# First version of a fused layernorm, Mamba-style selective scan and gated FFN block in raw Bass, with per-engine hardware loops and hand-placed semaphores

A Trainium2 kernel in raw Bass, reviewed for correctness before it was run.

## The reference

~~~python
import numpy as np
import jax
import jax.numpy as jnp
def _softmax(x, axis=-1):
    return jax.nn.softmax(x, axis=axis)
def _gelu(x):
    return jax.nn.gelu(x, approximate=True)
def _silu(x):
    return jax.nn.silu(x)
def _sigmoid(x):
    return jax.nn.sigmoid(x)
def _layernorm(x, axis=-1, eps=1e-05):
    m = jnp.mean(x, axis=axis, keepdims=True)
    v = jnp.var(x, axis=axis, keepdims=True)
    return (x - m) / jnp.sqrt(v + eps)
def _scatter_add(tgt, idx, src, axis=0):
    return tgt.at[idx].add(src)
def _segment_sum(src, seg, n):
    return jax.ops.segment_sum(src, seg, n)
kernel_name = 'mk_prb_d1_jaxref_r8_7f5ccd'
def setup_inputs(seed: int=0):
    np.random.seed(seed)
    _w = jnp.asarray
    def _L0_attn_setup():
        import jax, jax.numpy as jnp
        import numpy as np
        H = 512
        D = 1024
        N = 16
        K = 4
        R = 32
        BATCH = 1
        L = 256
        EPS = 1e-06
        def _rmsnorm(x, w):
            return x * jax.lax.rsqrt(jnp.mean(x * x, axis=-1, keepdims=True) + EPS) * w
        key = jax.random.key(seed)
        ks = jax.random.split(key, 10)
        s = 0.02
        return {'hidden_states': jax.random.normal(ks[0], (BATCH, L, H), jnp.float32), 'W_in': jax.random.normal(ks[1], (2 * D, H), jnp.float32) * s, 'conv_w': jax.random.normal(ks[2], (D, K), jnp.float32) * s, 'conv_b': jax.random.normal(ks[3], (D,), jnp.float32) * s, 'Wx': jax.random.normal(ks[4], (R + 2 * N, D), jnp.float32) * s, 'dt_ln_w': jnp.ones((R,), jnp.float32), 'b_ln_w': jnp.ones((N,), jnp.float32), 'c_ln_w': jnp.ones((N,), jnp.float32), 'Wdt': jax.random.normal(ks[5], (D, R), jnp.float32) * s, 'dt_bias': jax.random.normal(ks[6], (D,), jnp.float32) * s, 'A': -jnp.exp(jax.random.normal(ks[7], (D, N), jnp.float32) * 0.5), 'D_param': jnp.ones((D,), jnp.float32), 'W_out': jax.random.normal(ks[8], (H, D), jnp.float32) * s}
    _L0_attn_in = _L0_attn_setup()
    def _L0_ffn_setup():
        import jax, jax.numpy as jnp
        import numpy as np
        HD, M = (512, 1792)
        key = jax.random.key(seed)
        k_x, k_g, k_u, k_d = jax.random.split(key, 4)
        scale = 1.0 / np.sqrt(HD)
        x = jax.random.normal(k_x, (4, 256, HD), dtype=jnp.float16)
        W_gate = jax.random.normal(k_g, (M, HD), dtype=jnp.float16) * jnp.float16(scale)
        W_up = jax.random.normal(k_u, (M, HD), dtype=jnp.float16) * jnp.float16(scale)
        W_down = jax.random.normal(k_d, (HD, M), dtype=jnp.float16) * jnp.float16(1.0 / np.sqrt(M))
        return {'x': x, 'W_gate': W_gate, 'W_up': W_up, 'W_down': W_down}
    _L0_ffn_in = _L0_ffn_setup()
    _d = {'L0_attn_hidden_states': _L0_attn_in['hidden_states'], 'L0_attn_W_in': _L0_attn_in['W_in'], 'L0_attn_conv_w': _L0_attn_in['conv_w'], 'L0_attn_conv_b': _L0_attn_in['conv_b'], 'L0_attn_Wx': _L0_attn_in['Wx'], 'L0_attn_dt_ln_w': _L0_attn_in['dt_ln_w'], 'L0_attn_b_ln_w': _L0_attn_in['b_ln_w'], 'L0_attn_c_ln_w': _L0_attn_in['c_ln_w'], 'L0_attn_Wdt': _L0_attn_in['Wdt'], 'L0_attn_dt_bias': _L0_attn_in['dt_bias'], 'L0_attn_A': _L0_attn_in['A'], 'L0_attn_D_param': _L0_attn_in['D_param'], 'L0_attn_W_out': _L0_attn_in['W_out'], 'L0_ffn_W_gate': _L0_ffn_in['W_gate'], 'L0_ffn_W_up': _L0_ffn_in['W_up'], 'L0_ffn_W_down': _L0_ffn_in['W_down']}
    _x0 = _d['L0_attn_hidden_states']
    _d['L0_attn_hidden_states'] = jax.random.normal(jax.random.fold_in(jax.random.key(seed), 1), (2, 1024, 512), dtype=_x0.dtype)
    del _x0
    return _d
def reference(L0_attn_hidden_states, L0_attn_W_in, L0_attn_conv_w, L0_attn_conv_b, L0_attn_Wx, L0_attn_dt_ln_w, L0_attn_b_ln_w, L0_attn_c_ln_w, L0_attn_Wdt, L0_attn_dt_bias, L0_attn_A, L0_attn_D_param, L0_attn_W_out, L0_ffn_W_gate, L0_ffn_W_up, L0_ffn_W_down):
    def _L0_attn_ref(hidden_states, W_in, conv_w, conv_b, Wx, dt_ln_w, b_ln_w, c_ln_w, Wdt, dt_bias, A, D_param, W_out):
        import jax, jax.numpy as jnp
        import numpy as np
        H = 512
        D = 1024
        N = 16
        K = 4
        R = 32
        BATCH = 1
        L = 256
        EPS = 1e-06
        def _rmsnorm(x, w):
            return x * jax.lax.rsqrt(jnp.mean(x * x, axis=-1, keepdims=True) + EPS) * w
        proj = hidden_states @ W_in.T
        u, gate = jnp.split(proj, 2, axis=-1)
        x = jnp.transpose(u, (0, 2, 1))
        x = jax.lax.conv_general_dilated(x, conv_w[:, None, :], window_strides=(1,), padding=[(K - 1, 0)], dimension_numbers=('NCH', 'OIH', 'NCH'), feature_group_count=D)
        u = jax.nn.silu(jnp.transpose(x, (0, 2, 1)) + conv_b)
        ssm_p = u @ Wx.T
        dt, Bm, Cm = jnp.split(ssm_p, [R, R + N], axis=-1)
        dt = _rmsnorm(dt, dt_ln_w)
        Bm = _rmsnorm(Bm, b_ln_w)
        Cm = _rmsnorm(Cm, c_ln_w)
        delta = jax.nn.softplus(dt @ Wdt.T + dt_bias)
        def step(state, xs):
            d_t, B_t, C_t, u_t = xs
            dA = jnp.exp(d_t[..., None] * A)
            state = dA * state + (d_t * u_t)[..., None] * B_t[:, None, :]
            y_t = jnp.einsum('bdn,bn->bd', state, C_t)
            return (state, y_t)
        init = jnp.zeros((hidden_states.shape[0], D, N), hidden_states.dtype)
        xs = (jnp.swapaxes(delta, 0, 1), jnp.swapaxes(Bm, 0, 1), jnp.swapaxes(Cm, 0, 1), jnp.swapaxes(u, 0, 1))
        _, ys = jax.lax.scan(step, init, xs)
        y = jnp.swapaxes(ys, 0, 1) + u * D_param
        y = y * jax.nn.silu(gate)
        return y @ W_out.T
    def _L0_ffn_ref(x, W_gate, W_up, W_down):
        import jax, jax.numpy as jnp
        import numpy as np
        HD, M = (512, 1792)
        gate = jnp.einsum('bsh,mh->bsm', x, W_gate)
        up = jnp.einsum('bsh,mh->bsm', x, W_up)
        h = jax.nn.silu(gate) * up
        out = jnp.einsum('bsm,hm->bsh', h, W_down)
        return out
    x = L0_attn_hidden_states
    xn = _layernorm(x, axis=-1)
    x = x + _L0_attn_ref(xn, L0_attn_W_in, L0_attn_conv_w, L0_attn_conv_b, L0_attn_Wx, L0_attn_dt_ln_w, L0_attn_b_ln_w, L0_attn_c_ln_w, L0_attn_Wdt, L0_attn_dt_bias, L0_attn_A, L0_attn_D_param, L0_attn_W_out) + _L0_ffn_ref(xn, L0_ffn_W_gate, L0_ffn_W_up, L0_ffn_W_down)
    return x
_drawn_inputs = setup_inputs
def setup_inputs(seed=0):
    import zlib
    import numpy as np
    out = dict(_drawn_inputs(seed))
    spreads = {'L0_attn_dt_ln_w': (1.0, 0.6),
     'L0_attn_b_ln_w': (1.0, 0.6),
     'L0_attn_c_ln_w': (1.0, 0.6),
     'L0_attn_D_param': (1.0, 0.6)}
    factors = {'L0_attn_W_in': 6.037,
     'L0_attn_conv_w': 6.165,
     'L0_attn_conv_b': 5.093,
     'L0_attn_Wx': 5.766,
     'L0_attn_Wdt': 8.0,
     'L0_attn_dt_bias': 8.0,
     'L0_attn_A': 8.0,
     'L0_attn_W_out': 5.241,
     'L0_ffn_W_gate': 3.441,
     'L0_ffn_W_up': 3.234,
     'L0_ffn_W_down': 3.234}
    for name, (base, spread) in spreads.items():
        noise = np.random.default_rng([zlib.crc32(name.encode()), seed]).standard_normal(out[name].shape)
        drawn = base * np.exp(spread * noise) if base else spread * noise
        out[name] = jnp.asarray(drawn.astype(out[name].dtype))
    for name, factor in factors.items():
        out[name] = (out[name] * factor).astype(out[name].dtype)
    return out
~~~

## The kernel

A first version; none has passed the check yet.

The kernel computes x + SSM(LN(x)) + FFN(LN(x)) for two batches, in four chunks of 512 tokens, each engine running its own nested `Fori` loops. The in-projection, causal conv, RMS norms and softplus come first. Then 16 state indices are scanned one by one with `tensor_tensor_scan`, and 28 FFN tile units per chunk are interleaved into the first 14 steps to fill the tensor engine. Precision is kept by hi/lo splits in fp16 and fp32r. Large buffers (`h`, `b`, `yT`) double as scratch, and cumulative semaphores with initial credits order the whole.

~~~python
from contextlib import ExitStack
import concourse.bass as bass
from concourse import mybir
F32 = mybir.dt.float32
F32R = mybir.dt.float32r
F16 = mybir.dt.float16
ALU = mybir.AluOpType
ACT = mybir.ActivationFunctionType
AX = mybir.AxisListType
P = 128
BATCH, SEQ, H = 2, 1024, 512
D, N, TAPS, R = 1024, 16, 4, 32
M = 1792
T = 512
HALVES = SEQ // T
CHUNKS = BATCH * HALVES
TT = T // P
HT = H // P
DT = D // P
MT = M // P
G = 2
GQ = DT // G
S = 2
ST = T // S
SB = ST // P
W = 2
K = MT // W
LN_EPS, RMS_EPS = 1e-5, 1e-6
SSM = R + 2 * N
def build(nc, x, w_in, conv_w, conv_b, w_x, dt_ln, b_ln, c_ln, w_dt, dt_bias, a_mat, d_par, w_out, w_gu, w_dn,
          b_rows, out):
    with ExitStack() as ctx:
        def sb(name, shape, dt=F32):
            return ctx.enter_context(nc.sbuf_tensor(name, shape, dt))
        def bank(name):
            return ctx.enter_context(nc.psum_tensor(name, [P, 512], F32))
        def sem(name):
            return ctx.enter_context(nc.semaphore(name))
        wdn = sb("wdn", [P, MT, H], F32R)
        wx = sb("wx", [P, DT, SSM])
        wdt = sb("wdt", [R, D])
        cw = sb("cw", [P, DT, TAPS])
        cb = sb("cb", [P, DT])
        dtb = sb("dtb", [P, DT])
        dpar = sb("dpar", [P, DT])
        amat = sb("amat", [P, DT, N])
        lnw = sb("lnw", [P, SSM])
        ident = sb("ident", [P, P])
        minus_half = sb("minus_half", [P, TT * 3])
        win = sb("win", [P, 2, 2, HT, P])
        wgu = sb("wgu", [P, W, 2, HT, P], F16)
        wout = sb("wout", [P, 2, H])
        brow = sb("brow", [P, 2, T])
        acc = sb("acc", [P, TT, H])
        xhi = sb("xhi", [P, HT, T], F16)
        xlo = sb("xlo", [P, HT, T], F16)
        u = sb("u", [P, DT, T])
        gate = sb("gate", [P, DT, T])
        delta = sb("delta", [P, DT, T])
        du = sb("du", [P, DT, T])
        yT = sb("yT", [P, TT, D])
        h = sb("h", [P, G, GQ, T])
        b = sb("b", [P, G, GQ, T])
        state = sb("state", [P, DT, N])
        carry = sb("carry", [P, DT, TAPS - 1])
        stats = sb("stats", [P, TT, 6])
        meanvar = sb("meanvar", [P, TT, 2])
        veps = sb("veps", [P, TT])
        rstd = sb("rstd", [P, TT])
        ss = sb("ss", [P, TT, SSM])
        sq = sb("sq", [P, TT, SSM])
        sw = sb("sw", [P, TT, SSM])
        ssn = sb("ssn", [P, TT, SSM])
        ms = sb("ms", [P, TT, 3])
        mse = sb("mse", [P, TT, 3])
        rms = sb("rms", [P, TT, 3])
        th = sb("th", [P, W, ST])
        v = sb("v", [P, W, ST])
        hf = sb("hf", [P, W, ST])
        hhi = sb("hhi", [P, W, ST], F32R)
        hlo = sb("hlo", [P, W, ST], F32R)
        xn = h[:, 0]
        xnT = h[:, 1]
        pre = b[:, :, :, :].rearrange("p g q t -> p (g q t)")
        UP = T + TAPS - 1
        upad = [pre[:, i * 516:i * 516 + UP] for i in range(2)]
        conv = [pre[:, 1032 + i * T:1032 + (i + 1) * T] for i in range(2)]
        ssT = pre[0:SSM, 2056:2056 + T]
        dtB = pre[0:R + N, 2568:2568 + T]
        y1 = [pre[:, i * T:(i + 1) * T] for i in range(2)]
        y2 = [pre[:, (2 + i) * T:(3 + i) * T] for i in range(2)]
        wdn16 = yT[:, :, :].rearrange("p t d -> p (t d)").bitcast(F16)[:, 0:MT * H]
        pA = [bank(f"pA{i}") for i in range(2)]
        pT = [bank(f"pT{i}") for i in range(2)]
        pG = [bank(f"pG{i}") for i in range(2)]
        pO = [bank(f"pO{i}") for i in range(2)]
        s_const, s_wdn16, s_x, s_win, s_gu, s_wo, s_brow = (sem(n) for n in (
            "consts_in", "wdn16_in", "x_in", "win_in", "gu_in", "wout_in", "brow_in"))
        s_brows, s_out = sem("b_rows_stored"), sem("out_stored")
        s_id0, s_ident, s_half, s_wdn = sem("ident_zero"), sem("ident_done"), sem("half_done"), sem("wdn_done")
        s_zero, s_fresh = sem("yT_zero"), sem("carry_zero")
        s_stats, s_mv, s_veps, s_rstd, s_xn = (sem(n) for n in ("stats", "meanvar", "veps", "rstd", "xn"))
        s_xT, s_xcopy, s_xlo = sem("x_turned"), sem("x_copied"), sem("x_low")
        s_inproj, s_head, s_upad, s_tap, s_gate, s_conv, s_tail, s_u = (sem(n) for n in (
            "inproj", "upad_head", "upad_tile", "last_tap", "gate_done", "conv_done", "carry_kept", "u_done"))
        s_ssm, s_ssT, s_ssN, s_ss, s_ms, s_mse, s_rms, s_sw, s_ssn = (sem(n) for n in (
            "ssm", "ssT", "ss_turned", "ss", "mean_squares", "ms_eps", "rms", "ss_weighted", "ss_normed"))
        s_dtT, s_dtB = sem("dtB_turned"), sem("dtB")
        s_z, s_abs, s_relu, s_soft, s_delta, s_du = (sem(n) for n in (
            "z", "z_abs", "z_relu", "soft", "delta", "du"))
        s_b, s_state, s_exp, s_scan, s_hT, s_stt = (sem(n) for n in (
            "b_done", "state_kept", "exp_done", "scan_done", "h_turned", "y_added"))
        s_up, s_tanh, s_v, s_hf, s_hhi, s_hlo, s_down, s_ffn = (sem(n) for n in (
            "up_done", "tanh_done", "v_done", "hf_done", "hhi_done", "hlo_done", "down_done", "ffn_added"))
        s_yT, s_y1, s_y2, s_wout, s_final = (sem(n) for n in (
            "y_turned", "y_skip", "y_gated", "outproj", "final"))
        B0, SCAN0, STT0, FFN0 = 2 * G, 2, 2, W
        def per_chunk(c, count, i):
            return c * count + (i + 1)
        def per_n(c, n, count, i):
            return (c * N + n) * count + (i + 1)
        def unit(c, it, w):
            return c * (S * MT) + it * W + (w + 1)
        def states(c, bt, n, g):
            return per_n(c, n, G, g) + (bt + 1)
        def chunk_loops(eng, chunk, start=None):
            with eng.Fori(0, BATCH) as bt:
                if start:
                    start(bt)
                with eng.Fori(0, HALVES) as half:
                    chunk(bt * HALVES + half, bt)
        def scan_loops(step, after, eng):
            with eng.Fori(0, S) as s:
                step(s * K, s, 0, True, False)
                with eng.Fori(1, K - 1) as k:
                    step(s * K + k, s, k, False, False)
                step(s * K + (K - 1), s, K - 1, False, True)
                if after:
                    after(s)
            for n in range(S * K, N):
                step(n, None, None, False, False)
        def plain(eng):
            eng.wait_ge(s_ident, 1)
        ds = bass.ds
        consts = [(wx[:], w_x), (wdt[:], w_dt), (cw[:], conv_w), (cb[:], conv_b), (dtb[:], dt_bias),
                  (dpar[:], d_par), (amat[:], a_mat), (lnw[:, 0:R], dt_ln.partition_broadcast(P)),
                  (lnw[:, R:R + N], b_ln.partition_broadcast(P)), (lnw[:, R + N:SSM], c_ln.partition_broadcast(P))]
        block = ctx.enter_context(nc.Block())
        @block.sync
        def _(sp):
            sp.dma_start(wdn16, w_dn).then_inc(s_wdn16, 16)
            for tile, dram in consts:
                sp.dma_start(tile, dram).then_inc(s_const, 16)
            def chunk(c, bt):
                sp.dma_start(acc[:], x[c]).then_inc(s_x, 16)
                for j in range(DT):
                    if j >= 2:
                        sp.wait_ge(s_inproj, per_chunk(c, DT, j - 2))
                    sp.dma_start(win[:, j % 2], w_in[j]).then_inc(s_win, 16)
                for j in range(2):
                    sp.dma_start(wout[:, j], w_out[j]).then_inc(s_wo, 16)
                sp.wait_ge(s_dtB, c + 1)
                sp.dma_start(b_rows[c], dtB[R:R + N, :]).then_inc(s_brows, 16)
                sp.wait_ge(s_brows, (c + 1) * 16)
                plain(sp)
                def step(n, s, k, first, last):
                    sp.wait_ge(s_b, per_n(c, n, G, -G - 1) + B0)
                    sp.dma_start(brow[:, n % 2, :], b_rows[c, n].partition_broadcast(P)).then_inc(s_brow, 16)
                    if s is not None:
                        for w in range(W):
                            sp.wait_ge(s_up, unit(c, n, w) - W + FFN0)
                            sp.dma_start(wgu[:, w], w_gu[k * W + w]).then_inc(s_gu, 16)
                scan_loops(step, None, sp)
                for j in range(2, DT):
                    sp.wait_ge(s_wout, per_chunk(c, DT, j - 2))
                    sp.dma_start(wout[:, j % 2], w_out[j]).then_inc(s_wo, 16)
                sp.wait_ge(s_final, (c + 1) * TT)
                sp.dma_start(out[c], acc[:]).then_inc(s_out, 16)
                sp.wait_ge(s_out, (c + 1) * 16)
            chunk_loops(sp, chunk)
        @block.gpsimd
        def _(pool):
            pool.sem_inc(s_b, B0)
            pool.memset(ident[:], 0.0).then_inc(s_id0, 1)
            pool.memset(minus_half[:], -0.5).then_inc(s_half, 1)
            pool.wait_ge(s_id0, 1)
            pool.affine_select(out=ident[:], in_=ident[:], compare_op=ALU.not_equal, fill=1.0, base=0,
                               pattern=[[-1, P]], channel_multiplier=1).then_inc(s_ident, 1)
            pool.wait_ge(s_half, 1)
            pool.wait_ge(s_wdn, 1)
            def start(bt):
                pool.wait_ge(s_state, bt * (HALVES * N * G + 1))
                pool.wait_ge(s_tail, bt * (HALVES * DT))
                plain(pool)
                pool.memset(state[:], 0.0).then_inc(s_state, 1)
                pool.memset(carry[:], 0.0).then_inc(s_fresh, 1)
            def chunk(c, bt):
                pool.wait_ge(s_veps, c + 1)
                pool.tensor_tensor(rstd[:], veps[:], minus_half[:, 0:TT], ALU.pow).then_inc(s_rstd, 1)
                pool.memset(yT[:], 0.0).then_inc(s_zero, 1)
                pool.wait_ge(s_fresh, bt + 1)
                pool.wait_ge(s_tail, c * DT)
                for j in range(DT):
                    if j >= 2:
                        pool.wait_ge(s_conv, per_chunk(c, DT, j - 2) * (TAPS - 1))
                    plain(pool)
                    pool.tensor_copy(upad[j % 2][:, 0:TAPS - 1], carry[:, j]).then_inc(s_head, 1)
                    pool.wait_ge(s_head, per_chunk(c, DT, j))
                    pool.wait_ge(s_upad, per_chunk(c, DT, j))
                    plain(pool)
                    pool.tensor_copy(carry[:, j], upad[j % 2][:, T:UP]).then_inc(s_tail, 1)
                pool.wait_ge(s_mse, (c + 1) * 2)
                pool.tensor_tensor(rms[:].rearrange("p t k -> p (t k)"), mse[:].rearrange("p t k -> p (t k)"),
                                   minus_half[:], ALU.pow).then_inc(s_rms, 1)
                def make_b(n, g):
                    bn = brow[:, n % 2, :].unsqueeze(1).broadcast_to([P, GQ, T])
                    pool.tensor_tensor(b[:, g], du[:, g * GQ:(g + 1) * GQ], bn, ALU.mult).then_inc(s_b, 1)
                pool.wait_ge(s_du, (c + 1) * G)
                pool.wait_ge(s_brow, per_n(c, 0, 1, 0) * 16)
                for g in range(G):
                    make_b(0, g)
                def step(n, s, k, first, last):
                    more = s is not None or n < N - 1
                    if more:
                        pool.wait_ge(s_brow, per_n(c, n + 1, 1, 0) * 16)
                    for g in range(G):
                        pool.wait_ge(s_scan, per_n(c, n, DT, g * GQ + GQ - 1) + SCAN0)
                        plain(pool)
                        pool.tensor_copy(state[:, g * GQ:(g + 1) * GQ, ds(n, 1)],
                                         h[:, g, :, T - 1:T]).then_inc(s_state, 1)
                        if more:
                            make_b(n + 1, g)
                scan_loops(step, None, pool)
            chunk_loops(pool, chunk, start)
        @block.scalar
        def _(act):
            act.wait_ge(s_wdn16, 16)
            act.copy(wdn[:].rearrange("p m n -> p (m n)"), wdn16).then_inc(s_wdn, 1)
            act.wait_ge(s_const, 16 * len(consts))
            def chunk(c, bt):
                for k in range(HT):
                    act.wait_ge(s_xT, per_chunk(c, HT, k))
                    act.copy(xnT[:, k], pA[k % 2][:]).then_inc(s_xcopy, 1)
                    act.copy(xhi[:, k], pA[k % 2][:]).then_inc(s_xcopy, 1)
                def silu_u(j):
                    act.wait_ge(s_conv, per_chunk(c, DT, j) * (TAPS - 1))
                    act.activation(u[:, j], conv[j % 2], ACT.Silu).then_inc(s_u, 1)
                for j in range(DT):
                    act.wait_ge(s_inproj, per_chunk(c, DT, j))
                    if j >= 2:
                        act.wait_ge(s_tail, per_chunk(c, DT, j - 2))
                        act.wait_ge(s_conv, per_chunk(c, DT, j - 2) * (TAPS - 1))
                        act.wait_ge(s_u, per_chunk(c, DT, j - 2))
                    act.copy(upad[j % 2][:, TAPS - 1:UP], pO[j % 2][:]).then_inc(s_upad, 1)
                    act.activation(conv[j % 2], pO[j % 2][:], ACT.Identity, bias=cb[:, j:j + 1],
                                   scale=cw[:, j, TAPS - 1:TAPS]).then_inc(s_tap, 1)
                    act.activation(gate[:, j], pG[j % 2][:], ACT.Silu).then_inc(s_gate, 1)
                    if j >= 1:
                        silu_u(j - 1)
                silu_u(DT - 1)
                act.wait_ge(s_ssm, c + 1)
                act.copy(ssT, pT[0][0:SSM, :]).then_inc(s_ssT, 1)
                act.wait_ge(s_ssN, c + 1)
                act.copy(ss[:].rearrange("p t k -> p (t k)"), pT[1][:, 0:TT * SSM]).then_inc(s_ss, 1)
                act.activation(sq[:].rearrange("p t k -> p (t k)"), pT[1][:, 0:TT * SSM],
                               ACT.Square).then_inc(s_ss, 1)
                act.wait_ge(s_dtT, c + 1)
                act.copy(dtB, pT[0][0:R + N, :]).then_inc(s_dtB, 1)
                for j in range(DT):
                    act.wait_ge(s_z, per_chunk(c, DT, j))
                    act.activation(delta[:, j], pA[j % 2][:], ACT.Abs, bias=dtb[:, j:j + 1]).then_inc(s_abs, 1)
                for g in range(G):
                    act.wait_ge(s_abs, per_chunk(c, DT, g * GQ + GQ - 1))
                    act.activation(delta[:, g * GQ:(g + 1) * GQ], delta[:, g * GQ:(g + 1) * GQ], ACT.Exp,
                                   scale=-1.0).then_inc(s_soft, 1)
                for g in range(G):
                    act.wait_ge(s_soft, per_chunk(c, 2 * G, g))
                    act.activation(delta[:, g * GQ:(g + 1) * GQ], delta[:, g * GQ:(g + 1) * GQ], ACT.Ln,
                                   bias=1.0).then_inc(s_soft, 1)
                act.wait_ge(s_delta, (c + 1) * G)
                def step(n, s, k, first, last):
                    for j in range(DT):
                        act.wait_ge(s_scan, per_n(c, n, DT, j - 2) + SCAN0)
                        act.activation(pA[j % 2][:], delta[:, j], ACT.Exp,
                                       scale=amat[:, j, ds(n, 1)]).then_inc(s_exp, 1)
                    if s is not None:
                        for w in range(W):
                            act.wait_ge(s_up, unit(c, n, w) + FFN0)
                            act.activation(th[:, w], pG[w][:, 0:ST], ACT.Tanh, scale=0.5).then_inc(s_tanh, 1)
                        for w in range(W):
                            act.wait_ge(s_hf, unit(c, n, w) + FFN0)
                            act.wait_ge(s_down, unit(c, n, w) - W + FFN0)
                            act.copy(hhi[:, w], hf[:, w]).then_inc(s_hhi, 1)
                scan_loops(step, None, act)
            chunk_loops(act, chunk)
        @block.vector
        def _(dve):
            dve.sem_inc(s_scan, SCAN0)
            dve.sem_inc(s_stt, STT0)
            dve.sem_inc(s_hf, FFN0)
            dve.wait_ge(s_const, 16 * len(consts))
            def chunk(c, bt):
                dve.wait_ge(s_x, (c + 1) * 16)
                for t in range(TT):
                    dve.bn_stats(stats[:, t], acc[:, t]).then_inc(s_stats, 1)
                for t in range(TT):
                    dve.wait_ge(s_stats, per_chunk(c, TT, t))
                    plain(dve)
                    dve.bn_aggr(meanvar[:, t], stats[:, t]).then_inc(s_mv, 1)
                dve.wait_ge(s_mv, (c + 1) * TT)
                dve.tensor_scalar(veps[:], meanvar[:, :, 1], LN_EPS, None, ALU.add).then_inc(s_veps, 1)
                dve.wait_ge(s_rstd, c + 1)
                for t in range(TT):
                    dve.tensor_scalar(xn[:, t], acc[:, t], meanvar[:, t, 0:1], rstd[:, t:t + 1],
                                      ALU.subtract, ALU.mult).then_inc(s_xn, 1)
                for k in range(HT):
                    dve.wait_ge(s_xcopy, per_chunk(c, HT, k) * 2)
                    dve.tensor_tensor(xlo[:, k], xnT[:, k], xhi[:, k], ALU.subtract).then_inc(s_xlo, 1)
                for j in range(DT):
                    dve.wait_ge(s_head, per_chunk(c, DT, j))
                    dve.wait_ge(s_tap, per_chunk(c, DT, j))
                    for i in range(TAPS - 1):
                        if i:
                            dve.wait_ge(s_conv, per_chunk(c, DT, j - 1) * (TAPS - 1) + i)
                        dve.scalar_tensor_tensor(conv[j % 2], upad[j % 2][:, i:i + T], cw[:, j, i:i + 1],
                                                 conv[j % 2], ALU.mult, ALU.add).then_inc(s_conv, 1)
                dve.wait_ge(s_ss, (c + 1) * 2)
                parts = [(0, R), (R, R + N), (R + N, SSM)]
                for i, (lo, hi) in enumerate(parts):
                    dve.tensor_reduce(ms[:, :, i:i + 1], sq[:, :, lo:hi], AX.X, ALU.add).then_inc(s_ms, 1)
                dve.tensor_tensor(sw[:], ss[:], lnw[:].unsqueeze(1).broadcast_to([P, TT, SSM]),
                                  ALU.mult).then_inc(s_sw, 1)
                dve.wait_ge(s_ms, (c + 1) * 3)
                dve.tensor_scalar(mse[:, :, 0:1], ms[:, :, 0:1], 1.0 / R, RMS_EPS, ALU.mult, ALU.add).then_inc(s_mse, 1)
                dve.tensor_scalar(mse[:, :, 1:3], ms[:, :, 1:3], 1.0 / N, RMS_EPS, ALU.mult, ALU.add).then_inc(s_mse, 1)
                dve.wait_ge(s_rms, c + 1)
                dve.wait_ge(s_sw, c + 1)
                for i, (lo, hi) in enumerate(parts):
                    dve.tensor_tensor(ssn[:, :, lo:hi], sw[:, :, lo:hi],
                                      rms[:, :, i:i + 1].broadcast_to([P, TT, hi - lo]), ALU.mult).then_inc(s_ssn, 1)
                for j in range(DT):
                    dve.wait_ge(s_z, per_chunk(c, DT, j))
                    dve.tensor_scalar(du[:, j], pA[j % 2][:], dtb[:, j:j + 1], 0.0, ALU.add, ALU.max).then_inc(s_relu, 1)
                for g in range(G):
                    js = slice(g * GQ, (g + 1) * GQ)
                    dve.wait_ge(s_relu, (c + 1) * DT)
                    dve.wait_ge(s_soft, per_chunk(c, 2 * G, G + g))
                    dve.tensor_tensor(delta[:, js], delta[:, js], du[:, js], ALU.add).then_inc(s_delta, 1)
                    dve.wait_ge(s_delta, per_chunk(c, G, g))
                    dve.tensor_tensor(du[:, js], delta[:, js], u[:, js], ALU.mult).then_inc(s_du, 1)
                dve.wait_ge(s_zero, c + 1)
                plain(dve)
                def scan(n, g):
                    dve.wait_ge(s_b, per_n(c, n, G, g) + B0)
                    dve.wait_ge(s_state, states(c, bt, n, g - G))
                    for q in range(GQ):
                        j = g * GQ + q
                        dve.wait_ge(s_exp, per_n(c, n, DT, j))
                        dve.tensor_tensor_scan(h[:, g, q], pA[j % 2][:], b[:, g, q], state[:, j, ds(n, 1)],
                                               ALU.mult, ALU.add).then_inc(s_scan, 1)
                def add_y(n, g):
                    for t in range(TT):
                        i = g * TT + t
                        dve.wait_ge(s_hT, per_n(c, n, G * TT, i))
                        dve.scalar_tensor_tensor(yT[:, t, g * 512:(g + 1) * 512], pT[i % 2][:],
                                                 ssn[:, t, ds(n + (R + N), 1)], yT[:, t, g * 512:(g + 1) * 512],
                                                 ALU.mult, ALU.add).then_inc(s_stt, 1)
                def step(n, s, k, first, last):
                    for g in range(G):
                        scan(n, g)
                    add_y(n, 0)
                    if s is not None:
                        for w in range(W):
                            dve.wait_ge(s_tanh, unit(c, n, w))
                            dve.scalar_tensor_tensor(v[:, w], th[:, w], 1.0, pG[w][:, ST:2 * ST],
                                                     ALU.add, ALU.mult).then_inc(s_v, 1)
                        for w in range(W):
                            dve.wait_ge(s_v, unit(c, n, w))
                            dve.scalar_tensor_tensor(hf[:, w], pG[w][:, 0:ST], 0.5, v[:, w],
                                                     ALU.mult, ALU.mult).then_inc(s_hf, 1)
                    add_y(n, 1)
                    if s is not None:
                        for w in range(W):
                            dve.wait_ge(s_hhi, unit(c, n, w))
                            dve.tensor_tensor(hlo[:, w], hf[:, w], hhi[:, w].bitcast(F32),
                                              ALU.subtract).then_inc(s_hlo, 1)
                def add_ffn(s):
                    dve.wait_ge(s_down, unit(c, s * K + (K - 1), W - 1) + FFN0)
                    for t in range(SB):
                        dve.tensor_tensor(acc[:, ds(s * SB + t, 1)].squeeze(1), acc[:, ds(s * SB + t, 1)].squeeze(1),
                                          pO[t][:], ALU.add).then_inc(s_ffn, 1)
                scan_loops(step, add_ffn, dve)
                for j in range(DT):
                    dve.wait_ge(s_yT, per_chunk(c, DT, j))
                    dve.scalar_tensor_tensor(y1[j % 2], u[:, j], dpar[:, j:j + 1], pT[j % 2][:],
                                             ALU.mult, ALU.add).then_inc(s_y1, 1)
                    dve.wait_ge(s_y1, per_chunk(c, DT, j))
                    if j >= 2:
                        dve.wait_ge(s_wout, per_chunk(c, DT, j - 2))
                    dve.tensor_tensor(y2[j % 2], y1[j % 2], gate[:, j], ALU.mult).then_inc(s_y2, 1)
                dve.wait_ge(s_wout, (c + 1) * DT)
                dve.wait_ge(s_ffn, (c + 1) * S * SB)
                for t in range(TT):
                    dve.tensor_tensor(acc[:, t], acc[:, t], (pO + pA)[t][:], ALU.add).then_inc(s_final, 1)
            chunk_loops(dve, chunk)
        @block.tensor
        def _(pe):
            pe.sem_inc(s_up, FFN0)
            pe.sem_inc(s_down, FFN0)
            pe.wait_ge(s_const, 16 * len(consts))
            pe.wait_ge(s_ident, 1)
            pe.wait_ge(s_wdn, 1)
            def chunk(c, bt):
                pe.wait_ge(s_xn, (c + 1) * TT)
                for k in range(HT):
                    if k >= 2:
                        pe.wait_ge(s_xcopy, per_chunk(c, HT, k - 2) * 2)
                    for t in range(TT):
                        last = pe.transpose(pA[k % 2][:, t * P:(t + 1) * P], xn[:, t, k * P:(k + 1) * P], ident[:])
                    last.then_inc(s_xT, 1)
                pe.wait_ge(s_xcopy, (c + 1) * HT * 2)
                def ssm(j):
                    pe.wait_ge(s_u, per_chunk(c, DT, j))
                    return pe.matmul(pT[0][0:SSM, :], wx[:, j], u[:, j], start=(j == 0), stop=(j == DT - 1))
                for j in range(DT):
                    pe.wait_ge(s_win, per_chunk(c, DT, j) * 16)
                    if j >= 2:
                        pe.wait_ge(s_gate, per_chunk(c, DT, j - 2))
                        pe.wait_ge(s_tap, per_chunk(c, DT, j - 2))
                    for part, bank_ in ((0, pO[j % 2]), (1, pG[j % 2])):
                        for k in range(HT):
                            last = pe.matmul(bank_[:], win[:, j % 2, part, k], xnT[:, k],
                                             start=(k == 0), stop=(k == HT - 1))
                    last.then_inc(s_inproj, 1)
                    if j >= 2:
                        ssm(j - 2)
                ssm(DT - 2)
                ssm(DT - 1).then_inc(s_ssm, 1)
                pe.wait_ge(s_ssT, c + 1)
                plain(pe)
                for t in range(TT):
                    last = pe.transpose(pT[1][:, t * SSM:(t + 1) * SSM], ssT[:, t * P:(t + 1) * P],
                                        ident[0:SSM, 0:SSM])
                last.then_inc(s_ssN, 1)
                pe.wait_ge(s_ssn, (c + 1) * 3)
                plain(pe)
                for t in range(TT):
                    last = pe.transpose(pT[0][0:R + N, t * P:(t + 1) * P], ssn[:, t, 0:R + N], ident[:])
                last.then_inc(s_dtT, 1)
                pe.wait_ge(s_dtB, c + 1)
                for j in range(DT):
                    if j >= 2:
                        pe.wait_ge(s_abs, per_chunk(c, DT, j - 2))
                        pe.wait_ge(s_relu, per_chunk(c, DT, j - 2))
                    pe.matmul(pA[j % 2][:], wdt[:, j * P:(j + 1) * P], dtB[0:R, :],
                              start=True, stop=True).then_inc(s_z, 1)
                pe.wait_ge(s_xlo, (c + 1) * HT)
                plain(pe)
                def turn_h(n, g):
                    pe.wait_ge(s_scan, per_n(c, n, DT, g * GQ + GQ - 1) + SCAN0)
                    for t in range(TT):
                        i = g * TT + t
                        pe.wait_ge(s_stt, per_n(c, n, G * TT, i - 2) + STT0)
                        for q in range(GQ):
                            last = pe.transpose(pT[i % 2][:, q * P:(q + 1) * P],
                                                h[:, g, q, t * P:(t + 1) * P], ident[:])
                        last.then_inc(s_hT, 1)
                def up(n, s, w):
                    pe.wait_ge(s_gu, unit(c, n, w) * 16)
                    pe.wait_ge(s_hf, unit(c, n, w) - W + FFN0)
                    for part in range(2):
                        for k in range(HT):
                            for xx in (xhi, xlo):
                                last = pe.matmul(pG[w][:, part * ST:(part + 1) * ST], wgu[:, w, part, k],
                                                 xx[:, k, ds(s * ST, ST)], start=(k == 0 and xx is xhi),
                                                 stop=(k == HT - 1 and xx is xlo))
                    last.then_inc(s_up, 1)
                def down(n, k, w, first, last_):
                    pe.wait_ge(s_hlo, unit(c, n, w))
                    for t in range(SB):
                        for hh in (hhi, hlo):
                            last = pe.matmul(pO[t][:], hh[:, w, t * P:(t + 1) * P],
                                             wdn[:, ds(k * W + w, 1)].squeeze(1),
                                             start=(first and w == 0 and hh is hhi),
                                             stop=(last_ and w == W - 1 and hh is hlo))
                    last.then_inc(s_down, 1)
                def step(n, s, k, first, last):
                    if s is not None:
                        for w in range(W):
                            up(n, s, w)
                    for g in range(G):
                        turn_h(n, g)
                    if s is not None:
                        if first:
                            pe.wait_ge(s_ffn, c * (S * SB) + s * SB)
                        for w in range(W):
                            down(n, k, w, first, last)
                scan_loops(step, None, pe)
                def turn_y(j):
                    if j >= 2:
                        pe.wait_ge(s_y1, per_chunk(c, DT, j - 2))
                    for t in range(TT):
                        last = pe.transpose(pT[j % 2][:, t * P:(t + 1) * P], yT[:, t, j * P:(j + 1) * P], ident[:])
                    last.then_inc(s_yT, 1)
                def project(j):
                    pe.wait_ge(s_wo, per_chunk(c, DT, j) * 16)
                    pe.wait_ge(s_y2, per_chunk(c, DT, j))
                    for t in range(TT):
                        last = pe.matmul((pO + pA)[t][:], y2[j % 2][:, t * P:(t + 1) * P], wout[:, j % 2],
                                         start=(j == 0), stop=(j == DT - 1))
                    last.then_inc(s_wout, 1)
                pe.wait_ge(s_stt, per_n(c, N - 1, DT, DT - 1) + STT0)
                pe.wait_ge(s_ffn, (c + 1) * (S * SB))
                for j in range(DT):
                    turn_y(j)
                    if j >= 1:
                        project(j - 1)
                project(DT - 1)
            chunk_loops(pe, chunk)
def kernel(**inputs):
    import numpy as np
    import concourse.bacc as bacc
    from concourse.bass_utils import run_bass_kernel_spmd as run
    a = {k.replace("L0_", ""): np.asarray(v) for k, v in inputs.items()}
    def tiles(w, n):
        return w.reshape(n, P, -1).transpose(1, 0, 2)
    w_in = a["attn_W_in"].reshape(2, DT, P, HT, P).transpose(1, 4, 0, 3, 2)
    w_gu = np.stack([a["ffn_W_gate"], a["ffn_W_up"]]).reshape(2, MT, P, HT, P).transpose(1, 4, 0, 3, 2)
    arrays = {
        "x": a["attn_hidden_states"].reshape(CHUNKS, TT, P, H).transpose(0, 2, 1, 3),
        "w_in": w_in,
        "conv_w": tiles(a["attn_conv_w"], DT),
        "conv_b": a["attn_conv_b"].reshape(DT, P).T,
        "w_x": tiles(a["attn_Wx"].T, DT),
        "dt_ln": a["attn_dt_ln_w"], "b_ln": a["attn_b_ln_w"], "c_ln": a["attn_c_ln_w"],
        "w_dt": a["attn_Wdt"].T,
        "dt_bias": a["attn_dt_bias"].reshape(DT, P).T,
        "a_mat": tiles(a["attn_A"], DT),
        "d_par": a["attn_D_param"].reshape(DT, P).T,
        "w_out": a["attn_W_out"].T.reshape(DT, P, H),
        "w_gu": w_gu,
        "w_dn": tiles(a["ffn_W_down"].T, MT).reshape(P, MT * H),
    }
    arrays = {k: np.ascontiguousarray(v) for k, v in arrays.items()}
    nc = bacc.Bacc("TRN2", target_bir_lowering=False, num_devices=1)
    aps = {k: nc.dram_tensor(k, v.shape, mybir.dt.from_np(v.dtype), kind="ExternalInput").ap()
           for k, v in arrays.items()}
    aps["b_rows"] = nc.dram_tensor("b_rows", (CHUNKS, N, T), F32, kind="Internal").ap()
    aps["out"] = nc.dram_tensor("out", (CHUNKS, P, TT, H), F32, kind="ExternalOutput").ap()
    build(nc, **aps)
    got = run(nc, [arrays], core_ids=[0]).results[0]["out"]
    return got.transpose(0, 2, 1, 3).reshape(BATCH, SEQ, H)
~~~

## The check

The check is the build for the chip, then a run in the instruction-level simulator with its race detector on. The run must end, and the outputs must be finite and agree with the reference within bounds. The ways it can end:

A. it passes
B. a data race: two accesses to the same memory (SBUF, PSUM or DRAM) that nothing orders, a PSUM bank conflict among them
C. a semaphore race: a wait that different increments can meet, or an increment or clear that is not ordered with a wait and can change what the wait sees
D. deadlock or hang: instructions wait on each other for ever, whether the build finds the cycle, the simulator stops, or the run times out
E. NaN or inf turns up in an output or on the way
F. wrong values: finite, but they differ from the reference by more than the check allows
G. a read of memory that was never written or still holds another tile's data, or an access out of bounds
H. the build refuses the kernel: no space, an operand or instruction that the hardware rules do not allow, or a check of the builder such as low-precision accumulation
I. the chip stops the program with an error

## The review, before the run

**Space.** The SBUF tensors add up to about 203,200 bytes per partition. The Trainium skill's SBUF page leaves about 208 KiB (212,992 bytes) on trn2, so they fit. Eight PSUM banks and 67 semaphores are within limits.

**Counts, checked safe.**
- `s_b`: SP waits for `(cN+n)*2+2` against a credit of 4, which is exactly `make_b(n-2)` finished.
- `s_scan` and `s_stt`: credits of 2 match the two-deep reuse of `pA` and `pT`.
- FFN: `unit` runs to 28 per chunk. `s_up`, `s_hf` and `s_down` with credit 2 release `wgu`, `pG` and `hhi`/`hlo` one step later.
- `states(0,0,0,-G)` is 0, so the first scan does not wait directly for the `state` memset. `s_b` covers it, since `make_b` follows the memset on Pool.
- `s_conv` counts three per tile, and the inner wait `per_chunk(c, DT, j - 1) * (TAPS - 1) + i` is exact.

**Deadlock.** Within a step, `turn_h(n,1)` at i=6 needs the first `add_y(n,1)`, which follows `v` and `hf`. These need only `up(n)`, which PE has already done. `down(n)` needs `hlo`, after all of `turn_h`. No cycle was found, and SP's `brow`/`wgu` order adds none.

**Aliases, checked safe.**
- `wdn16` inside `yT`: Pool waits for `s_wdn` before the memset.
- `xn`/`xnT` inside `h`: the last Pool state copy precedes `s_rstd`, which DVE waits for.
- `dtB`, `ssT`, `conv` and `upad` inside `b`: `make_b(0)` follows `s_du` and the `b_rows` round trip.
- `y1`/`y2` inside `b`: written after the last scan.
- Same-engine chains (stats, taps, `v`, `delta`, `y1`) carry waits. `yT` accumulation is ordered through `s_hT` and `s_stt`.

**Layouts and numerics.** `w_in`, `w_gu`, `w_dn` and the conv tap order match the reference. Softplus as max(z,0)+ln(1+exp(-|z|)) and silu by tanh are right. Accumulation groups open at the same time use separate banks; the two halves of `pG[w]` run one after the other.

**DMA semaphores, doubtful.** `win` tiles 0 and 1 are issued back to back on `s_win`, and PE waits for 16 to use tile 0. `s_wo`, `s_gu` and `s_brow` do the same. The skill's DMA page asks for one semaphore per in-flight slot, because a later DMA's increments can fill an earlier wait. Whether the detector treats one SP queue as ordered decides this.

**PSUM banks, the weakest point.** Nearly every bank has one accessing engine at a time. `pA` is copied twice by ACT for `xnT`/`xhi`. `pO` is read twice by ACT. `pT[1]` feeds `ss` and `sq` on ACT alone. In the FFN, DVE reads `pG[w]` only after `s_tanh`.

The softplus input breaks the pattern. PE raises `s_z` once per tile, and two engines start on that value. ACT runs `act.activation(delta[:, j], pA[j % 2][:], ACT.Abs, ...)` after `act.wait_ge(s_z, per_chunk(c, DT, j))`. DVE runs `dve.tensor_scalar(du[:, j], pA[j % 2][:], ...)` after the same wait.

Neither waits for the other. `s_abs` and `s_relu` go only to PE, to ACT's later Exp and to DVE's later add. Both instructions read all 128 partitions and 512 columns of one bank, released by one increment, so they overlap on all eight tiles of every chunk.

The skill's PSUM page states that ScalarE and VectorE reading one bank and quadrant together is a collision, reads included. A `dve.wait_ge(s_abs, per_chunk(c, DT, j))` before the relu would order them. If the detector counts only pairs with a write, this passes unnoticed.

**Builder risk.** Register-valued indices such as `brow[:, n % 2, :]` and register-valued waits before many opcodes could be refused. The scattered `plain(eng)` waits suggest a known limit there.

**Least trust:** the two unordered readers of `pA[j % 2]` after `s_z`.

A 0.26, B 0.33, C 0.20, D 0.04, E 0.01, F 0.04, G 0.02, H 0.08, I 0.02

Forecast: B.

## The result

The version failed with a semaphore race.

~~~text
SemaphoreRace: PE (I-2231) waits for semaphore $103 win_in >= 16, which can be met by SP (I-82) (incremented it to 16) and also by SP (I-83) (incremented it to 32): on hardware the wait may pass after either.
~~~

## The repair

A later version passed the same check. Against the failing version:

~~~diff
--- before.py
+++ after.py
@@ -94,10 +94,11 @@
         pT = [bank(f"pT{i}") for i in range(2)]
         pG = [bank(f"pG{i}") for i in range(2)]
         pO = [bank(f"pO{i}") for i in range(2)]
-        s_const, s_wdn16, s_x, s_win, s_gu, s_wo, s_brow = (sem(n) for n in (
-            "consts_in", "wdn16_in", "x_in", "win_in", "gu_in", "wout_in", "brow_in"))
+        s_const, s_wdn16, s_x, s_brow = (sem(n) for n in ("consts_in", "wdn16_in", "x_in", "brow_in"))
+        s_win, s_gu, s_wo = ([sem(f"{n}{i}") for i in range(2)] for n in ("win_in", "gu_in", "wout_in"))
         s_brows, s_out = sem("b_rows_stored"), sem("out_stored")
         s_id0, s_ident, s_half, s_wdn = sem("ident_zero"), sem("ident_done"), sem("half_done"), sem("wdn_done")
+        s_passed = sem("passed")
         s_zero, s_fresh = sem("yT_zero"), sem("carry_zero")
         s_stats, s_mv, s_veps, s_rstd, s_xn = (sem(n) for n in ("stats", "meanvar", "veps", "rstd", "xn"))
         s_xT, s_xcopy, s_xlo = sem("x_turned"), sem("x_copied"), sem("x_low")
@@ -140,7 +141,7 @@
             for n in range(S * K, N):
                 step(n, None, None, False, False)
         def plain(eng):
-            eng.wait_ge(s_ident, 1)
+            eng.sem_inc(s_passed, 1)
         ds = bass.ds
         consts = [(wx[:], w_x), (wdt[:], w_dt), (cw[:], conv_w), (cb[:], conv_b), (dtb[:], dt_bias),
                   (dpar[:], d_par), (amat[:], a_mat), (lnw[:, 0:R], dt_ln.partition_broadcast(P)),
@@ -156,27 +157,31 @@
                 for j in range(DT):
                     if j >= 2:
                         sp.wait_ge(s_inproj, per_chunk(c, DT, j - 2))
-                    sp.dma_start(win[:, j % 2], w_in[j]).then_inc(s_win, 16)
+                    sp.dma_start(win[:, j % 2], w_in[j]).then_inc(s_win[j % 2], 16)
                 for j in range(2):
-                    sp.dma_start(wout[:, j], w_out[j]).then_inc(s_wo, 16)
+                    sp.dma_start(wout[:, j], w_out[j]).then_inc(s_wo[j], 16)
                 sp.wait_ge(s_dtB, c + 1)
                 sp.dma_start(b_rows[c], dtB[R:R + N, :]).then_inc(s_brows, 16)
                 sp.wait_ge(s_brows, (c + 1) * 16)
                 plain(sp)
                 def step(n, s, k, first, last):
                     sp.wait_ge(s_b, per_n(c, n, G, -G - 1) + B0)
+                    plain(sp)
+                    sp.wait_ge(s_brow, per_n(c, n, 1, -1) * 16)
+                    plain(sp)
                     sp.dma_start(brow[:, n % 2, :], b_rows[c, n].partition_broadcast(P)).then_inc(s_brow, 16)
                     if s is not None:
                         for w in range(W):
                             sp.wait_ge(s_up, unit(c, n, w) - W + FFN0)
-                            sp.dma_start(wgu[:, w], w_gu[k * W + w]).then_inc(s_gu, 16)
+                            sp.dma_start(wgu[:, w], w_gu[k * W + w]).then_inc(s_gu[w], 16)
                 scan_loops(step, None, sp)
                 for j in range(2, DT):
                     sp.wait_ge(s_wout, per_chunk(c, DT, j - 2))
-                    sp.dma_start(wout[:, j % 2], w_out[j]).then_inc(s_wo, 16)
+                    sp.dma_start(wout[:, j % 2], w_out[j]).then_inc(s_wo[j % 2], 16)
                 sp.wait_ge(s_final, (c + 1) * TT)
                 sp.dma_start(out[c], acc[:]).then_inc(s_out, 16)
                 sp.wait_ge(s_out, (c + 1) * 16)
+                plain(sp)
             chunk_loops(sp, chunk)
         @block.gpsimd
         def _(pool):
@@ -267,7 +272,7 @@
                 act.wait_ge(s_dtT, c + 1)
                 act.copy(dtB, pT[0][0:R + N, :]).then_inc(s_dtB, 1)
                 for j in range(DT):
-                    act.wait_ge(s_z, per_chunk(c, DT, j))
+                    act.wait_ge(s_relu, per_chunk(c, DT, j))
                     act.activation(delta[:, j], pA[j % 2][:], ACT.Abs, bias=dtb[:, j:j + 1]).then_inc(s_abs, 1)
                 for g in range(G):
                     act.wait_ge(s_abs, per_chunk(c, DT, g * GQ + GQ - 1))
@@ -423,7 +428,7 @@
                     pe.wait_ge(s_u, per_chunk(c, DT, j))
                     return pe.matmul(pT[0][0:SSM, :], wx[:, j], u[:, j], start=(j == 0), stop=(j == DT - 1))
                 for j in range(DT):
-                    pe.wait_ge(s_win, per_chunk(c, DT, j) * 16)
+                    pe.wait_ge(s_win[j % 2], per_chunk(c, DT // 2, j // 2) * 16)
                     if j >= 2:
                         pe.wait_ge(s_gate, per_chunk(c, DT, j - 2))
                         pe.wait_ge(s_tap, per_chunk(c, DT, j - 2))
@@ -466,7 +471,7 @@
                                                 h[:, g, q, t * P:(t + 1) * P], ident[:])
                         last.then_inc(s_hT, 1)
                 def up(n, s, w):
-                    pe.wait_ge(s_gu, unit(c, n, w) * 16)
+                    pe.wait_ge(s_gu[w], (c * (S * K) + n + 1) * 16)
                     pe.wait_ge(s_hf, unit(c, n, w) - W + FFN0)
                     for part in range(2):
                         for k in range(HT):
@@ -503,7 +508,7 @@
                         last = pe.transpose(pT[j % 2][:, t * P:(t + 1) * P], yT[:, t, j * P:(j + 1) * P], ident[:])
                     last.then_inc(s_yT, 1)
                 def project(j):
-                    pe.wait_ge(s_wo, per_chunk(c, DT, j) * 16)
+                    pe.wait_ge(s_wo[j % 2], per_chunk(c, DT // 2, j // 2) * 16)
                     pe.wait_ge(s_y2, per_chunk(c, DT, j))
                     for t in range(TT):
                         last = pe.matmul((pO + pA)[t][:], y2[j % 2][:, t * P:(t + 1) * P], wout[:, j % 2],
~~~

## Why

**The fault.** Several loads issued from SP shared one counting semaphore while two of them could be in flight. The message concerns the in-projection weights:

`sp.dma_start(win[:, j % 2], w_in[j]).then_inc(s_win, 16)`

SP's guard, `if j >= 2:` with `sp.wait_ge(s_inproj, per_chunk(c, DT, j - 2))`, starts at the third tile. The loads for j = 0 and j = 1 therefore go out with nothing between them. PE waits with `pe.wait_ge(s_win, per_chunk(c, DT, j) * 16)`. At c = 0, j = 0 this is (0 * 8 + 1) * 16 = 16, the value in the message, and no other trip gives 16.

The two increments that the tool names, to 16 and to 32, are the first two on `win_in`, so I-82 and I-83 are the loads of tiles 0 and 1. Each adds 16. If tile 1 completes first, or the two complete piecemeal, the count can reach 16 before tile 0 has landed, and PE may multiply with `win[:, 0]` incomplete.

The total is right once both loads are in, but a count cannot say which load supplied it. The overlap is not confined to the first pair. Tile j + 1 is released by the end of tile j - 1's matmuls, while tile j may still be arriving.

**Other streams of the same shape.**
- `s_wo`: tiles 0 and 1 of `w_out` are issued back to back.
- `s_gu`: the SP guard is `s_up >= unit(c, n, w)`, and with a credit of 2 both loads of the first step go out at once.
- `s_brow`: the guard is `s_b >= (c * 16 + n) * 2 + 2`. At c = 0 this is 2, then 4, both met by the credit of 4, so rows 0 and 1 can be in flight together.

The printed report concerns `win_in`. Reports for these three are not shown.

**The repair.** `s_win`, `s_gu` and `s_wo` become lists of two, one semaphore per buffer slot. PE's wait becomes `pe.wait_ge(s_win[j % 2], per_chunk(c, DT // 2, j // 2) * 16)`, which counts four loads per slot and chunk. The next load into a slot follows `s_inproj` for the tile before it in that slot, and PE raises that only after its own wait on that tile. Each semaphore thus has one load in flight, and 16 more can come only from it.

`s_wo[j % 2]` works the same way through `s_wout`. `s_gu[w]` counts S * K = 14 loads per slot and chunk, so its wait is `(c * (S * K) + n + 1) * 16`. `s_brow` stays single, but SP now waits `per_n(c, n, 1, -1) * 16` before issuing row n, so the previous row has landed first. This is a cure and does not merely quiet the checker. The cost is that `brow` loads no longer overlap each other.

**Lines unrelated to this message.**
- `act.wait_ge(s_relu, per_chunk(c, DT, j))` puts ACT's read of `pA[j % 2]` after DVE's. It removes the unordered pair of PSUM readers. Whether the check would have reported that pair is not shown.
- `plain` changes from a wait on `s_ident` to an increment of `s_passed`, on which nothing waits, and extra `plain(sp)` calls appear. They do not tell the loads apart. What they were needed for is not settled.

Only the whole repair was run, so its parts cannot be weighed separately.

## On a chip

The fault can do harm on a chip. The Trainium skill's DMA page says that completion is not FIFO per issuing engine, and that two DMAs in flight on one semaphore can let a wait pass with part of the earlier one still stale, as was observed on trn2 in one test program. Here that would mean matmuls on incomplete weights and wrong numbers; how often the timing of this kernel would allow it is not shown.

## The review in hindsight

The review named the cause and chose another letter. It wrote that "`win` tiles 0 and 1 are issued back to back on `s_win`, and PE waits for 16 to use tile 0", listed `s_wo`, `s_gu` and `s_brow` beside it, and gave C 0.20 against 0.33 for B.

The step that went wrong is "Whether the detector treats one SP queue as ordered decides this." It left open a point that the page it cited answers for the chip, though not for the detector: loads on one queue are not ordered in completion, and early increments of a later load can fill an earlier wait. With that, the wait for 16 at c = 0, j = 0 is ambiguous by arithmetic alone.

Program order was not used either. PE waits on `s_win` in the in-projection, well before `s_z` is first raised for the softplus input. If both faults were real, the `s_win` wait is the one met first, so the earlier suspect deserved more weight if the check reports in the order of execution, which this one report does not show.

The doubt about two readers of `pA[j % 2]` rested on the PSUM page, and the repair does order them. No run shows the check objecting to that pair.

## What to carry to other kernels

For every DMA stream that prefetches into two or more slots, list the loads that can be in flight when the consumer waits. If two of them raise the same semaphore, a wait for less than the total of all of them cannot tell which has landed, even when they come from one engine's queue and the totals are exact. Give each slot its own semaphore and check that a second load on it cannot be in flight before the wait for the first has passed, or wait for the previous load before issuing the next. When two suspects remain, ask which one the program reaches first.
